# A change to a kernel

A Trainium2 kernel in raw Bass. Each change is traced through the code before it is run; then its result is given, and at the end why.

## The inputs

The reference program's inputs, by name, type and shape:

~~~text
x: float32 [3125, 64]
src: int32 [53125]
dst: int32 [53125]
edge_attr_32: float32 [53125, 32]
edge_type_3: int32 [53125]
edge_weight: float32 [53125]
L0_gnn_eps: float32 [3]
L0_gnn_W1: float32 [3, 64, 64]
L0_gnn_b1: float32 [3, 64]
L0_gnn_g1: float32 [3, 64]
L0_gnn_be1: float32 [3, 64]
L0_gnn_W2: float32 [3, 64, 64]
L0_gnn_b2: float32 [3, 64]
L0_gnn_g2: float32 [3, 64]
L0_gnn_be2: float32 [3, 64]
L0_gnn_bn_g: float32 [3, 64]
L0_gnn_bn_be: float32 [3, 64]
L1_gnn_W1: float32 [96, 128]
L1_gnn_b1: float32 [128]
L1_gnn_W2: float32 [128, 64]
L1_gnn_b2: float32 [64]
L1_gnn_W3: float32 [128, 128]
L1_gnn_b3: float32 [128]
L1_gnn_W4: float32 [128, 64]
L1_gnn_b4: float32 [64]
L2_gnn_Wl: float32 [64, 64]
L2_gnn_bl: float32 [64]
L2_gnn_Wa: float32 [32, 1]
L2_gnn_ba: float32 [1]
L2_gnn_Wd: float32 [64, 64]
L2_gnn_bd: float32 [64]
L2_gnn_Wf: float32 [192, 1]
L2_gnn_bf: float32 [1]
L3_gnn_weight: float32 [3, 64, 64]
L3_gnn_gamma: float32 [64]
L3_gnn_beta: float32 [64]
~~~

## The kernel

This version passes the check below. Parts that the changes do not touch are left out, as marked.

~~~python
import math
from contextlib import ExitStack, contextmanager
import concourse.bass as bass
from concourse import mybir
from concourse.alu_op_type import AluOpType as ALU
F32 = mybir.dt.float32
I32 = mybir.dt.int32
BF16 = mybir.dt.bfloat16
F16 = mybir.dt.float16
U16 = mybir.dt.uint16
ACT = mybir.ActivationFunctionType
AX = mybir.AxisListType.X
N = 3125
C = 64
E_EDGES = 53125
FE = 32
# ... lines 17 to 20 left out
WIN = 32
NP_, NT = 125, 25
BANK = 512
STEP = BANK - WIN
NB = -(-N // STEP)
HALF = 8
BODY = 2 * HALF
T_GIVEN = -(-E_EDGES // (TILE * BODY)) * BODY
BLOCKS = -(-N // WIN)
T_SORTED = -(-(T_GIVEN + BLOCKS) // BODY) * BODY
CH = 4
NCH = -(-NT // CH)
# ... lines 33 to 42 left out
SLOTS = 128
SB = NT + 1
BLOCK_ROWS = SLOTS * SB
REC = 4 + FE
# ... lines 47 to 52 stand in the diff
TOTALS = 1
CELLS = TOTALS + NT + 1
SQUARED = N_CONSTS + NT // 5
DST_HOT = SQUARED + NT // 5
PIECES = 3
YP = PIECES * C + 4
# ... lines 59 to 65 left out
class Chain:
    def __init__(self, eng, sem):
        self.eng, self.sem, self.n, self.i = eng, sem, 0, None
# ... lines 69 to 76 left out
    def loop(self, rounds, per):
        before = self.n
        with self.eng.Fori(0, rounds) as i:
            self.i, self.per = i, per
            yield i
            assert self.n == before + per, (self.n - before, per)
        self.i, self.n = None, before + per * rounds
class Carver:
    def __init__(self, whole, at=0):
        self.whole, self.at = whole, at
    def __call__(self, shape, dt=F32):
        each = math.prod(shape[1:])
        words = -(-each * (2 if dt in (BF16, F16, U16) else 4) // 32) * 8
        got = self.whole[0:shape[0], self.at:self.at + words]
        self.at += words
        assert self.at <= self.whole.shape[1], self.at
        if dt != F32:
            got = got.bitcast(dt)
        got = got[:, 0:each]
        if len(shape) > 2:
            names = [f"d{k}" for k in range(1, len(shape))]
            got = got.rearrange(f"p ({' '.join(names)}) -> p {' '.join(names)}",
                                **{n: k for n, k in zip(names, shape[1:])})
        return got
class Edges:
    def __init__(self, t, ch, src, dst, rel, wgt, dst_t, attr):
        self.t, self.ch, self.nc, self.rounds = t, ch, t // ch, t // BODY
        self.src, self.dst, self.rel, self.wgt, self.dst_t, self.attr = src, dst, rel, wgt, dst_t, attr
        assert self.nc * ch == t and ch % 4 == 0 and ch <= 128 and self.nc <= 6
# ... lines 106 to 109 left out
def build(nc, I, out):
    def dram(name, shape, dt=F32):
        return nc.dram_tensor(name, shape, dt, kind="Internal").ap()
    recs = dram("recs", [NT * BLOCK_ROWS + SLOTS, REC])
# ... lines 114 to 122 left out
    gin_tab = [dram(f"gin_tab{k}", [N, C]) for k in range(2)]
    edge_tab = dram("edge_tab", [N, HID])
    att_tab = dram("att_tab", [N, ROW2])
    va_tab = dram("va_tab", [N + WIN, 2 * HEADS])
# ... lines 127 to 132 stand in the diff
        TM = T_SORTED
        ident = sb("ident", [128, 128])
        iota_f = sb("iota_f", [128, 128])
        pidx_i = sb("pidx_i", [128, 5], I32)
# ... lines 137 to 156 left out
        xt_rows = sb("xt_rows", [C + 2, N])
        xn = sb("xn", [NP_, NT, C])
        yn = sb("yn", [NP_, NT, C])
        agg = sb("agg", [128, N])
        y1 = sb("y1", [128, N + WIN])
# ... lines 162 to 166 left out
        arena = sb("arena", [128, ARENA])
        iota_i = sb("iota_i", [128, 128], I32)
# ... lines 169 to 175 left out
        flag = sb("flag", [1, 1], I32)
        keep = Carver(arena)
# ... lines 178 to 180 left out
        block_at = keep([128, NT])
        slot_row = keep([128, T_GIVEN], I32)
        rec_at = keep.at
        rec_in = keep([128, T_GIVEN, REC])
        rest_at = keep.at
        rk = Carver(arena, rest_at)
        src_r, dst_r, dst_n, dst_w = (rk([128, T_GIVEN], I32) for _ in range(4))
        tile_no = rk([128, T_GIVEN], I32)
        src_blk, dst_blk, test, rank_f = (rk([128, T_GIVEN]) for _ in range(4))
        rank_i, high_i = (rk([128, T_GIVEN], I32) for _ in range(2))
        src_h, dst_h = (rk([128, T_GIVEN], F16) for _ in range(2))
        oh_src, oh_dst = (rk([128, NT, T_GIVEN], F16) for _ in range(2))
        rk1 = Carver(y1)
        run_f, run_i = rk1([NT, T_GIVEN + 1]), rk1([NT, T_GIVEN], I32)
        run16, pick = rk1([NT, T_GIVEN], F16), rk1([NT, NT, 128], F16)
# ... lines 196 to 198 left out
        broken, trash, limit = rk([128, 4]), rk([128, 1]), rk([NT, NT])
        padding = rk([128, SB * REC])
        sh = Carver(arena, rest_at)
        recd = [sh([128, SB * REC]) for _ in range(2)]
# ... lines 203 to 212 left out
        yp = [agg[0:NP_, 0:NT * YP // 2].bitcast(BF16).rearrange("p (i f) -> p i f", f=YP), None]
        attr_t = [[attr_t0[:, 0:4 * SLOTS], attr_t0[:, 4 * SLOTS:7 * SLOTS]],
                  [agg[:, N - 4 * SLOTS:N], y1[:, N - 3 * SLOTS:N]]]
        z_all = yn
        tail = Carver(arena, sh.at)
# ... lines 218 to 223 stand in the diff
        yp[1] = y1[0:NP_, 0:NT * YP // 2].bitcast(BF16).rearrange("p (i f) -> p i f", f=YP)
        adj_end = ring.at
        e1_at = Carver(arena, rec_at)
        px = e1_at([NP_, NT, PIECES, HID], BF16)
# ... lines 228 to 230 left out
        assert e1_at.at <= rest_at
        e2_at = Carver(arena, rest_at)
# ... lines 233 to 240 left out
        p3 = e2_at([NP_, NT, PIECES, ROW2], BF16)
        assert e2_at.at >= sh.at
        pre = [e2_at([128, 4 * HID]) for _ in range(2)]
        low_end, high_end = e1_at.at, e2_at.at
        ln1_sq = y1[0:NP_, 0:13 * C].rearrange("p (i f) -> p i f", f=C)
        px_rest = [y1[0:NP_, 13 * C + 4 * HID * k:13 * C + 4 * HID * (k + 1)] for k in range(2)]
        m_act = [y1[:, k * CH * NP_:(k + 1) * CH * NP_] for k in range(2)]
        ln_sq = y1[0:NP_, 2 * CH * NP_:2 * CH * NP_ + CH * C].rearrange("p (i f) -> p i f", f=C)
        between = Carver(arena, low_end)
# ... lines 250 to 252 left out
        assert between.at <= rest_at
        at1 = Carver(arena, rec_at)
# ... lines 255 to 259 left out
        assert at1.at <= low_end
        row_s, row_d = src_row
        at1 = Carver(arena, e1_in0_at)
        huc.append(at1([128, SB, UW]))
        hot32 += [at1([128, 4, 128]) for _ in range(2)]
        assert at1.at <= e1_in0_at + SB * HID
        at1 = Carver(arena, e1_in0_at + SB * HID)
        hot_st = [at1([128, SB * SLOTS], BF16)]
        hot_dt[0] = at1([128, SB * SLOTS], BF16)
        assert at1.at == src_hot_at
        ln3_sq = Carver(arena, at1.at)([NP_, NT, C])
        hot_st.append(at1([128, SB * SLOTS], BF16))
        huc.append(at1([128, SB, UW]))
        at_agg = Carver(agg)
# ... lines 274 to 276 left out
        ROW = C + HEADS
# ... lines 278 to 281 left out
        peak3 = [at1([NP_, PIECES, HEADS]) for _ in range(2)]
        num_t = at1([C + HEADS, NP_])
        assert at1.at <= p3_at
        at1 = Carver(arena, high_end - 2 * 4 * HID)
# ... lines 286 to 288 left out
        at2 = Carver(y1)
        xmsg = [at2([128, HALF, ROW]) for _ in range(3)]
        PICK = PIECES * HEADS + 1
# ... lines 292 to 294 left out
        rl = Carver(arena, rec_at)
# ... lines 296 to 335 left out
        dst_tm = trio[:, :, :, :, :].bitcast(I32).rearrange("p a h k w -> p (a h k w)")[:, 0:6 * TILE]\
            .rearrange("p (c n) -> p c n", n=TILE)
        row2 = late[0:1, 0:2 * N].rearrange("p (a n) -> p a n", a=2)
        su = late[:, 0:HEADS * TM].rearrange("p (t k) -> p t k", k=HEADS)
        wtv = late[:, HEADS * TM:].rearrange("p (t k) -> p t k", k=2 * HEADS)
        q_row = late[0:1, HEADS * TM:HEADS * TM + N + WIN]
# ... lines 342 to 345 left out
        rcp_all = late[:, N:2 * N]
# ... lines 347 to 351 left out
        smax = y1[0:HEADS, :]
# ... lines 353 to 355 left out
        def bank(b, n=BANK, off=0):
            return ps[:, b * BANK + off:b * BANK + off + n]
        START = ("rank_in", "padded", "params", "consts", "dve", "ranked", "counted", "flag", "filed0", "filed1")
# ... lines 359 to 361 left out
        def sem(name):
            if name in sems:
                return sems[name]
            if name not in branch_sems:
                if len(branch_sems) == len(by_branch):
                    by_branch.append(ctx.enter_context(nc.semaphore(f"branch{len(by_branch)}")))
                branch_sems[name] = by_branch[len(branch_sems)]
            return branch_sems[name]
# ... lines 370 to 383 left out
        V, A, M = nc.vector, nc.scalar.activation, nc.tensor.matmul
# ... lines 385 to 391 left out
            return bass.ds(i * BODY + h * HALF, HALF)
        def sp_start(sp):
            for to, of in ((src_r, "src_e"), (dst_r, "dst_e"), (dst_n, "dst_next"), (dst_w, "dst_far")):
# ... lines 395 to 401 stand in the diff
                     (wgin[:, 0:3, :], I["L0_gnn_W1"].rearrange("l a b -> a l b")),
                     (wgin[:, 3:6, :], I["L0_gnn_W2"].rearrange("l a b -> a l b")),
                     (w1a, I["L1_gnn_W1"][0:C, :]), (w1b[0:FE, :], I["L1_gnn_W1"][C:C + FE, :]),
# ... lines 405 to 410 left out
            sp.wait_ge(sem("consts"), N_CONSTS)
            loads += [(wz[FE * k:FE * k + FE, HID * k:HID * k + HID], I["L1_gnn_W1"][C:C + FE, :]) for k in range(4)]
            assert len(loads) == N_LOADS
# ... lines 414 to 420 stand in the diff
        def sp_quarter(sp, q):
            sp.dma_start(rec_in[:, q * QUARTER:(q + 1) * QUARTER, :],
                         I["rec_e"][:, q * QUARTER:(q + 1) * QUARTER, :]).then_inc(sem(f"rec_in{q}"), 16)
        def pool_start(pool):
# ... lines 425 to 429 left out
            g.iota(tile_no, pattern=[[1, T_GIVEN]], base=0, channel_multiplier=0).then_inc(sem("consts"), 1)
            g.memset(strip, 0.0).then_inc(sem("consts"), 1)
            pool.wait_ge(sem("consts"), 6)
            g.memset(padding.bitcast(I32).rearrange("p (j f) -> p j f", f=REC)[:, :, 0:2], FAR)\
# ... lines 434 to 443 left out
        def dve_min_max(dve, chain, E):
            d = dst_tm[0:E.ch, 0:E.nc, :]
            near = work[0:E.ch, 0, 0:E.nc, :]
            V.scalar_tensor_tensor(out=near, in0=d, scalar=float(FAR), in1=d, op0=ALU.is_lt,
# ... lines 448 to 450 left out
            chain(V.tensor_reduce(span[0:E.ch, 0:E.nc], near, AX, ALU.max))
            chain(V.tensor_tensor(span[0:E.ch, 0:E.nc], span[0:E.ch, 0:E.nc], base_f[0:E.ch, 0:E.nc],
                                  ALU.subtract))
            chain(V.tensor_scalar(base_f[0:E.ch, 0:E.nc], base_f[0:E.ch, 0:E.nc], float(N - 1), None,
# ... lines 455 to 458 left out
        def dve_start(dve, chain):
            dve.wait_ge(sem("consts"), 8)
            V.tensor_copy(iota_f[:, :], iota_i[:, :]).then_inc(sem("dve"), 1)
# ... lines 462 to 469 left out
            for mask, n, c in ((jmask, WIN, 1), (kmask, HEADS, 2), (m4, 4, 3), (sel4, NT, 4)):
                V.tensor_scalar(mask[:, :], iota_f[:, 0:n], pidx_f[:, c:c + 1], None, ALU.is_equal)
            V.tensor_copy(iota16[:, :], iota_f[:, :])
            V.tensor_scalar(lower16, iota_f[:, :], pidx_f[:, 0:1], None, ALU.is_gt)
            chain(V.tensor_scalar(trash, pidx_f[:, 0:1], float(NT * BLOCK_ROWS), None, ALU.add))
            dve_rank(dve, chain)
        def dve_folds(dve, chain):
# ... lines 477 to 486 left out
            chain(V.tensor_tensor(fpq[:, 1:2], prm[0:C, P_WF + 1:P_WF + 2], prm[0:C, P_WF + 2:P_WF + 3],
                                  ALU.subtract))
            for k, of in ((0, fold[:, 2:5, :].rearrange("p a b -> p (a b)")), (9, prm[0:C, P_BNB:P_BNB + 3])):
                n = of.shape[1]
                chain(V.tensor_tensor(tabn[0:C, 1, k * C:(k + n) * C].rearrange("p (a b) -> p a b", b=C),
                                      ident[0:C, 0:C].unsqueeze(1).to_broadcast([C, n, C]),
                                      of.unsqueeze(2).to_broadcast([C, n, C]), ALU.mult))
# ... lines 494 to 498 left out
        def dve_rank(dve, chain):
            V.memset(strip[:, NT - 1:NT], 1.0)
            V.memset(run_f[:, 0:1], 0.0)
            dve.wait_ge(sem("rank_in"), 64)
            for to, of in ((src_blk, src_r), (dst_blk, dst_r)):
                V.tensor_scalar(to, of, -float(NP_ // 2), 1.0 / NP_, ALU.add, ALU.mult).then_inc(sem("dve"), 1)
                chain.n += 1
            for step in (MAGIC, -MAGIC):
                dve.wait_ge(sem("dve"), chain.n)
                for to in (src_blk, dst_blk):
# ... lines 509 to 511 left out
            V.tensor_scalar(dst_h, dst_blk, float(NT), None, ALU.min).then_inc(sem("dve"), 1)
            chain.n += 1
            chain(V.tensor_copy(src_h, src_blk))
            for k in range(NT):
                V.tensor_scalar(oh_src[:, k, :], src_h, float(k), None, ALU.is_equal).then_inc(sem("ranked"), 1)
            dve.wait_ge(sem("consts"), N_CONSTS)
            dve.wait_ge(sem("counted"), TOTALS)
            chain(V.tensor_tensor_scan(run_f[:, 1:T_GIVEN + 1], zeros[0:NT, 0:T_GIVEN], bank(7, T_GIVEN)[0:NT, :],
                                       0.0, ALU.add, ALU.add))
            chain(V.tensor_copy(run_i, run_f[:, 0:T_GIVEN]))
            chain(V.tensor_scalar(run_i, run_i, 255, None, ALU.bitwise_and))
            V.tensor_copy(run16, run_i).then_inc(sem("ranked"), 1)
            dve_places(dve, chain)
            chain(V.memset(broken, 0.0))
            chain(V.tensor_tensor(test, dst_r, dst_n, ALU.is_gt))
            chain(V.tensor_reduce(broken[:, 0:1], test, AX, ALU.max))
            chain(V.tensor_tensor(test, dst_r, dst_w, ALU.is_ge))
# ... lines 529 to 537 stand in the diff
            chain(V.tensor_tensor(four, bank(0, 4 * NT)[0:4 * NT, :].rearrange("p (k j) -> p k j", j=4),
                                  m4[0:4 * NT, :].unsqueeze(1).to_broadcast([4 * NT, NT, 4]), ALU.mult))
            V.tensor_reduce(test[0:4 * NT, 128:128 + NT], four, AX, ALU.add).then_inc(sem("ranked"), 1)
            dve.wait_ge(sem("counted"), CELLS + 1)
            chain(V.tensor_tensor(test[0:NT, 0:NT], bank(0, NT, 256)[0:NT, :], limit, ALU.is_gt))
            V.tensor_reduce(broken[0:NT, 3:4], test[0:NT, 0:NT], AX, ALU.max).then_inc(sem("ranked"), 1)
# ... lines 544 to 546 left out
        def rank_bank(k):
            return bank(1 + k % 6, T_GIVEN)
        def dve_places(dve, chain):
            for k in range(NT):
                dve.wait_ge(sem("counted"), TOTALS + k + 1)
                V.copy_predicated(rank_f, oh_src[:, k, :].bitcast(U16), rank_bank(k)).then_inc(sem("ranked"), 1)
                dve.wait_ge(sem("ranked"), RUNS + k + 1)
            chain(V.tensor_copy(rank_i, rank_f))
            chain(V.tensor_scalar(high_i, rank_i, 7, None, ALU.logical_shift_right))
            chain(V.tensor_scalar(high_i, high_i, 1, None, ALU.bitwise_and))
            chain(V.tensor_scalar(rank_i, rank_i, SLOTS - 1, None, ALU.bitwise_and))
            chain(V.tensor_tensor(test, src_blk, dst_blk, ALU.is_equal))
            chain(V.tensor_tensor(test, test, high_i, ALU.mult))
# ... lines 560 to 570 stand in the diff
            for k in range(NT):
                ins = A(oh_dst[:, k, :], dst_h, ACT.Square, bias=iota_f[:, k:k + 1], scale=-1.0)
                if k % 5 == 4:
# ... lines 574 to 578 left out
        def pe_start(pe):
            for k in range(NT):
                pe.wait_ge(sem("ranked"), k + 1)
                ins = M(bank(7, T_GIVEN)[0:NT, :], strip[:, NT - 1 - k:2 * NT - 1 - k], oh_src[:, k, :], start=k == 0,
                        stop=k == NT - 1)
            ins.then_inc(sem("counted"), 1)
            for k in range(NT):
                if k == 0:
                    pe.wait_ge(sem("consts"), N_CONSTS)
                    pe.wait_ge(sem("ranked"), RUNS)
                if k >= 6:
                    pe.wait_ge(sem("ranked"), RUNS + k - 5)
# ... lines 591 to 593 left out
            src_by_quarter, dst_by_quarter = (oh.rearrange("p k (j u) -> p (k j) u", u=QUARTER) for oh in (oh_src, oh_dst))
            for u in range(QUARTER):
                ins = M(bank(0, 4 * NT)[0:4 * NT, :], dst_by_quarter[:, :, u], src_by_quarter[:, :, u], start=u == 0,
                        stop=u == QUARTER - 1, skip_group_check=True)
            ins.then_inc(sem("counted"), 1)
            pe.wait_ge(sem("ranked"), PLACES + 1)
            M(bank(0, NT, 256)[0:NT, :], sel4[0:4 * NT, :], test[0:4 * NT, 128:128 + NT], start=True, stop=True)\
                .then_inc(sem("counted"), 1)
            pe.wait_ge(sem("ranked"), PLACES + 2)
            M(bank(7, 4, 128)[0:1, :], ones[:, 0:1], broken, start=True, stop=True).then_inc(sem("counted"), 1)
        def sp_edges(sp, E):
            for to, of in ((src_i[:, 0:E.t], E.src), (dst_i[:, 0:E.t], E.dst), (rel_i[:, 0:E.t], E.rel),
                           (wgt[:, 0:E.t], E.wgt)):
                sp.dma_start(to, of).then_inc(sem("edges_in"), 16)
        def dve_edges(dve, chain, E):
            ch = E.ch
            b = base_f[0:ch, 0:E.nc]
            chain(V.tensor_scalar(bank_from[0:ch, 0:NB - 1], iota_f[0:ch, 1:NB], float(STEP), None, ALU.mult))
# ... lines 612 to 617 left out
            chain(V.scalar_tensor_tensor(out=off_f[0:ch, 0:E.nc], in0=off_f[0:ch, 0:E.nc], scalar=float(WIN),
# ... lines 619 to 625 left out
            for c in range(E.nc):
# ... lines 627 to 630 left out
                chain(V.tensor_tensor(dst_loc[:, at], dst_i[:, at], bank(c, ch), ALU.subtract))
            with dve.Fori(0, E.rounds) as i:
                at = bass.ds(i * BODY, BODY)
                V.tensor_tensor(onehot[:, at, :], dst_loc[:, at].unsqueeze(2).to_broadcast([TILE, BODY, WIN]),
                                iota_f[:, 0:WIN].unsqueeze(1).to_broadcast([TILE, BODY, WIN]), ALU.is_equal)\
                    .then_inc(sem("onehot_ready"), 1)
            V.scalar_tensor_tensor(out=rel_i[:, 0:E.t], in0=rel_i[:, 0:E.t], scalar=float(N),
# ... lines 638 to 684 left out
        def dve_norm(dve, chain, q, after=None, base=None):
# ... lines 686 to 951 left out
        def sp_gin(sp, E):
            sp.wait_ge(sem("weights_made"), 7)
            for to, of in ((w3_rows[C:C + 1, :], b23[:, :]), (watt[C + 1:C + 2, :], batt[:, :]),
                           (xt_rows[C + 1:C + 2, :], ones[0:NT, 0:NP_])):
                sp.dma_start(to, of).then_inc(sem("rows_in"), 16)
# ... lines 957 to 1196 left out
        def sp_att_tables(sp, E):
# ... lines 1198 to 1202 left out
            sp.dma_start(va_tab[N:N + WIN, :], I["nought"][:, 0:2 * HEADS]).then_inc(sem("va_tail"), 16)
# ... lines 1204 to 1457 left out
        def dve_soft(dve, chain, E):
# ... lines 1459 to 1495 left out
            for c in range(NCH):
                n = chunk(c)
                dve.wait_ge(sem("o_tr"), c + 1)
                got = bank(c % 2, n * (C + HEADS))[0:NP_, :].rearrange("p (a b) -> p a b", b=C + HEADS)
# ... lines 1500 to 1589 left out
        def dve_rel(dve, chain, E):
            dve.wait_ge(sem("back_ev"), 3 * NCH)
            chain(V.tensor_reduce(bnst[:, 0:1], xt[:, :], AX, ALU.add))
            V.tensor_scalar(bnst[:, 1:2], bnst[:, 0:1], -1.0 / N, None, ALU.mult).then_inc(sem("bn_mean"), 1)
# ... lines 1594 to 1623 left out
        def sp_rel(sp, E):
            for c in range(NCH):
                sp.wait_ge(sem("rel_ev"), sum(1 for cc, _ in PAIRS if cc <= c))
# ... lines 1627 to 1635 left out
        def sp_out(sp, base=6, parts=PARTS):
# ... lines 1637 to 1654 left out
        at_blk, first, held, before, full = (rest[:, 840 + k:841 + k] for k in range(5))
# ... lines 1656 to 1659 left out
        def dve_sort(dve, chain):
# ... lines 1661 to 1670 left out
            with chain.loop(BLOCKS, 13) as i:
# ... lines 1672 to 1676 left out
                chain(V.tensor_scalar(full, bank(0, 1, 1), float(TILE - 1), None, ALU.add))
# ... lines 1678 to 1686 left out
            chain(V.tensor_scalar(spare, pidx_f[:, 0:1], float(T_SORTED * TILE), None, ALU.add))
            chain(V.tensor_scalar(member, blk, float(FAR // WIN), spare, ALU.is_equal, ALU.mult))
# ... lines 1689 to 1718 left out
        def act_sort(act):
# ... lines 1720 to 1724 left out
            with act.Fori(0, T_GIVEN // HALF) as i:
# ... lines 1726 to 1728 left out
                for f, of in enumerate((src_i, dst_i, rel_i)):
                    A(rec_i[:, :, f], of[:, eight], ACT.Copy).then_inc(sem("rec_cols"), 1)
# ... lines 1731 to 1741 left out
            act.wait_ge(sem("attr_back"), T_SORTED // HALF + 1)
            act.wait_ge(sem("attr_stored"), 16 * (T_SORTED // HALF + 1))
            act.sem_inc(sem("dst_back"), 1)
# ... lines 1745 to 1753 stand in the diff
                sp.dma_start(to, I[of]).then_inc(sem("edges_in"), 16)
            sp.wait_ge(sem("empty_ready"), 1)
            with sp.Fori(0, T_SORTED // HALF + 1) as i:
                sp.dma_start(records[bass.ds(i * (HALF * TILE), HALF * TILE), :]
                             .rearrange("(k p) f -> p k f", p=TILE), empty).then_inc(sem("emptied"), 16)
            with sp.Fori(0, T_GIVEN // HALF) as i:
# ... lines 1760 to 1762 left out
            sp.wait_ge(sem("rec_free"), T_GIVEN // HALF + 1)
# ... lines 1764 to 1775 left out
        def pool_sort(pool):
            g = nc.gpsimd
            pool.wait_ge(sem("fb_start"), 1)
            g.memset(src_i[:, T_GIVEN:TM + BODY], 0).then_inc(sem("fb_consts"), 1)
            g.memset(rel_i[:, T_GIVEN:TM + BODY], 0).then_inc(sem("fb_consts"), 1)
            g.memset(rows[:, :, :, C:C + 1], 1.0).then_inc(sem("fb_consts"), 1)
            pool.wait_ge(sem("emptied"), 16 * (T_SORTED // HALF + 1))
            with pool.Fori(0, T_GIVEN // HALF) as i:
# ... lines 1784 to 1836 left out
            pe_rel(pe, E)
        def last_tile(d):
            return min((83 * d + 103) // 5, T_GIVEN - 1)
# ... lines 1840 to 1861 stand in the diff
                        in_=rec_in[:, t, :], in_offset=None).then_inc(sem(f"filed{c % 2}"), 16)
        AHEAD_FROM = 7
        OPEN = 4
# ... lines 1865 to 1884 left out
        def sp_shadow(sp):
            for q in range(1, 4):
                sp_quarter(sp, q)
            sp.wait_ge(sem("weights_made"), 7)
# ... lines 1889 to 1895 stand in the diff
            for d in range(NT):
                if d < NT - 1:
                    sp_e1(sp, d, 0)
# ... lines 1899 to 1929 left out
        def adj_landed(l, b):
            if l == 1:
                return 16 * (b // NA + 1)
# ... lines 1933 to 1941 stand in the diff
                sp.dma_start(recd[d % 2], block_rows(d)).then_inc(sem(f"block_in{d % 2}"), 16)
        def sp_block_out(sp, d):
            if d < NT - 1:
# ... lines 1945 to 1951 left out
        def sp_e1(sp, d, half):
            a, b = ((0, 16), (16, SB))[half]
            sp.wait_ge(sem("e1_made"), 8 * d + ((4, 8) if d < NT - 1 else (4, 7))[half])
            sp.dma_start(e1_out[d][:, a * HID:b * HID], e1_buf[:, a * HID:b * HID])\
                .then_inc(sem(f"e1_stored{half}"), 16)
# ... lines 1957 to 1967 stand in the diff
                if 2 <= step <= NT + 1:
                    dve_z(dve, chain, 0, step - 2)
                if 2 <= step < NT:
                    d = step
                    dve.wait_ge(sem(f"adj_stored{d % 2}"), 16 * (d // 2))
                    dve.wait_ge(sem("z_mm"), d - 1)
                    for g in range(2):
# ... lines 1975 to 1980 stand in the diff
                if 1 <= step <= NT:
                    d = step - 1
# ... lines 1983 to 2000 left out
                if step == LN1_AT + 4:
                    ln1_end(dve, chain, 0)
# ... lines 2003 to 2017 stand in the diff
            V.scalar_tensor_tensor(out=ids[:, 2, :], in0=got_i[:, :, 2], scalar=128.0, in1=ids[:, 1, :],
                                   op0=ALU.mult, op1=ALU.add)
            V.tensor_copy(w_all[:, d, :], got[:, :, 3]).then_inc(sem("ids_made"), 1)
# ... lines 2021 to 2030 left out
        def dve_hot(d, a, b):
            wide = [128, b - a, SLOTS // 2, 2]
            steps = iota16.rearrange("p (n t) -> p n t", t=2).unsqueeze(1).to_broadcast(wide)
            for kind, to in ((1, hot_s), (0, hot_d)):
                ins = V.tensor_tensor(to[d % 2][:, a:b, :].rearrange("p j (n t) -> p j n t", t=2), steps,
                                      twice[d % 2][:, kind, a:b, :].unsqueeze(2).to_broadcast(wide), ALU.is_equal)
            return ins
# ... lines 2038 to 2043 stand in the diff
                d = step
                if d < NT - 1:
                    pe.wait_ge(sem("attr_turned"), 2 * d + 1)
                    if d:
                        pe.wait_ge(sem("e1_made"), 8 * d)
# ... lines 2049 to 2065 left out
                if d < NT - 1:
                    pe.wait_ge(sem("e1_made"), 8 * d + 4)
                    pe_e1_half(pe, d, 1)
                if d < NT:
# ... lines 2070 to 2075 stand in the diff
                    wait_cast(pe, d, 6)
                    pe_turn(pe, d + 1, 1)
                for l in range(3):
                    pe_tail(pe, l, step)
                for l in (1, 2):
                    if 26 * l - 1 <= step < 26 * l - 1 + OPEN:
# ... lines 2082 to 2084 left out
                        if l == 1:
                            pe.wait_ge(sem("attr_turned"), 2 * NT)
                            pe.wait_ge(sem("e1_made"), 8 * (NT - 1))
# ... lines 2088 to 2112 left out
        def wait_cast(engine, d, g):
            if d >= 2 and g < 2:
                engine.wait_ge(sem("adj_cast"), 2 * (d - 2) + g + 1)
            else:
                engine.wait_ge(sem("adj_made"), casts(d, g))
        def wait_cast_block(engine, d):
            wait_cast(engine, d, 1)
            wait_cast(engine, d, 6)
        def att_t(d, g):
            return attr_t[d % 2][g // 4][:, g % 4 * SLOTS:(g % 4 + 1) * SLOTS]
        def pe_turn(pe, d, part):
            pe.wait_ge(sem("ids_made"), d + 1)
            pe.wait_ge(sem("attr_packed"), d + 1)
# ... lines 2126 to 2145 left out
        def pe_e1_half(pe, d, half):
            for g in (range(4), range(4, 7))[half]:
                for r in range(min(4, SB - 4 * g)):
                    rows = slice(FE * r, FE * r + FE)
                    ins = M(bank(r, HID, (g - 4 * half) * HID), att_t(d, g)[rows, :],
# ... lines 2151 to 2157 stand in the diff
                .then_inc(sem("attr_packed"), 1)
        def act_turned(act, d):
            if d >= 2:
# ... lines 2161 to 2179 left out
        def act_e1_half(act, d, half):
# ... lines 2181 to 2184 left out
            for r in range(4):
                n = len(e1_slots(half, r))
                A(to[:, r:r + 4 * n - 3:4, :], bank(r, n * HID).rearrange("p (j h) -> p j h", h=HID), ACT.Copy)\
                    .then_inc(sem("e1_made"), 1)
        def pe_e1_last(pe):
            d = NT - 1
            for g, js in enumerate(groups(d)):
                if g >= 2:
                    pe.wait_ge(sem("e1_made"), 8 * d + g - 1)
# ... lines 2194 to 2196 left out
        def act_e1_last(act):
            d = NT - 1
            for g, js in enumerate(groups(d)):
# ... lines 2200 to 2202 left out
                A(e1_buf[:, 4 * g * HID:(4 * g + len(js)) * HID], bank(4 + g % 2, HID * len(js)), ACT.Copy)\
                    .then_inc(sem("e1_made"), 1)
# ... lines 2205 to 2262 left out
        def dve_z(dve, chain, l, p):
            got = z_bank(l, p)[0:NP_, :]
# ... lines 2265 to 2331 left out
        def act_mid(act, l, i, c):
            act.wait_ge(sem("y_left"), (l + 1) * NCH + i + 1)
            A(y_parts(l, c)[:, :, C:2 * C], y_rest[:, 0:chunk(c), :], ACT.Copy).then_inc(sem("y_mid"), 1)
        def dve_left(dve, l, i, c):
            dve.wait_ge(sem("y_high"), (l + 1) * NCH + i + 1)
            V.tensor_tensor(y_rest[:, 0:chunk(c), :], y_bank(l, i, c), y_parts(l, c)[:, :, 0:C], ALU.subtract)\
                .then_inc(sem("y_left"), 1)
        def dve_low(dve, l, i, c):
            n = (l + 1) * NCH + i
            dve.wait_ge(sem("y_mid"), n + 1)
            V.tensor_tensor(y_parts(l, c)[:, :, 2 * C:3 * C], y_rest[:, 0:chunk(c), :], y_parts(l, c)[:, :, C:2 * C],
                            ALU.subtract).then_inc(sem("y_low"), 1)
# ... lines 2344 to 2423 left out
        def sp_edge2(sp):
            sp.wait_ge(sem("deg_stored"), 16)
            sp.wait_ge(sem("e1_made"), 8 * (NT - 1) + 7)
# ... lines 2427 to 2465 left out
        def pe_px_turn(pe, i):
            c = ORDER1[i]
            pe.wait_ge(sem("xn_ready"), next(k for k, (a, b) in enumerate(PARTS1) if a <= tiles(c)[0] < b) + 1)
# ... lines 2469 to 2501 left out
        def dve_px_left(dve, i):
            dve.wait_ge(sem("tab_high"), i + 1)
            V.tensor_tensor(px_left(i), px_bank(i), px[:, px_at(i), 0, :], ALU.subtract).then_inc(sem("tab_left"), 1)
# ... lines 2505 to 2582 left out
        def dve_split(dve, bank_of, high, mid, low, left):
            for c in range(NCH):
                at = slice(c * CH, c * CH + chunk(c))
                dve.wait_ge(sem("tab_high"), c + 1)
                V.tensor_tensor(left(c), bank_of(c), high(at), ALU.subtract).then_inc(sem("tab_left"), 1)
                dve.wait_ge(sem("tab_mid"), c + 1)
                V.tensor_tensor(low(at), left(c), mid(at), ALU.subtract).then_inc(sem("tab_low"), 1)
# ... lines 2590 to 2734 left out
        def tables_att(dve, d):
# ... lines 2736 to 2740 left out
            V.tensor_scalar(hot_st[d % HS], row_s, pidx_f[:, 0:1], None, ALU.is_equal).then_inc(sem("rows_hot"), 1)
# ... lines 2742 to 2931 left out
        def pool_attention(pool):
            g = nc.gpsimd
            for step in range(1, NT + 5):
# ... lines 2935 to 2938 left out
                if step <= NT:
# ... lines 2940 to 2942 left out
                    g.tensor_tensor(second, first, hi(first), ALU.subtract).then_inc(sem("sel_left"), 1)
                    pool.wait_ge(sem("sel_left"), d + 1)
                    g.tensor_tensor(third, second, hi(second), ALU.subtract).then_inc(sem("sel_made"), 1)
        def dve_attention(dve, chain):
# ... lines 2947 to 2964 left out
            for step in range(NT + 5):
# ... lines 2966 to 3007 left out
                if 2 <= step <= NT + 1:
# ... lines 3009 to 3013 left out
                    got = bank(3, PICK * SB)[0:NP_, :].rearrange("p (j q) -> p j q", q=PICK)
# ... lines 3015 to 3022 left out
                    V.tensor_tensor(third, second, hi(second), ALU.subtract).then_inc(sem("peak_made"), 1)
# ... lines 3024 to 3034 left out
                if 0 <= m - 1 < NT:
                    d = m - 1
                    got = bank(6 + d % 2, ROW, 256)[0:NP_, :]
# ... lines 3038 to 3047 left out
                if 2 <= step <= NT + 1:
# ... lines 3049 to 3053 left out
                    V.tensor_tensor(over, alpha[d % 4], over, ALU.subtract).then_inc(sem("over_made"), 1)
# ... lines 3055 to 3185 left out
        def dve_rel2(dve, chain):
# ... lines 3187 to 3197 left out
            for n in range(len(PAIRS)):
# ... lines 3199 to 3212 left out
                if n == len(PAIRS) - 2:
                    dve.wait_ge(sem("back_ev"), 3 * NCH)
                    chain(V.tensor_reduce(bnst[:, 0:1], bn_sum[:, :], AX, ALU.add))
                    V.tensor_scalar(bnst[:, 1:2], bnst[:, 0:1], -1.0 / N, None, ALU.mult).then_inc(sem("bn_mean"), 1)
# ... lines 3217 to 3378 left out
def lay_out(inputs):
# ... lines 3380 to 3385 left out
    for at, name in ((P_B1, "L0_gnn_b1"), (P_G1, "L0_gnn_g1"), (P_BE1, "L0_gnn_be1"), (P_B2, "L0_gnn_b2"),
                     (P_G2, "L0_gnn_g2"), (P_BE2, "L0_gnn_be2"), (P_BNG, "L0_gnn_bn_g"),
                     (P_BNB, "L0_gnn_bn_be")):
# ... lines 3389 to 3391 left out
    for at, name in ((P_BL, "L2_gnn_bl"), (P_BD, "L2_gnn_bd"),
                     (P_GAMMA, "L3_gnn_gamma"), (P_BETA, "L3_gnn_beta")):
# ... lines 3394 to 3408 left out
    got = {
# ... lines 3410 to 3421 left out
        got[name] = a[name]
    return got
def kernel(**inputs):
# ... lines 3425 to 3433 left out
    got = run_bass_kernel_spmd(nc, [arrays], core_ids=[0])
    return np.asarray(got.results[0]["out"])
~~~

## The check

Each version is built for the chip and then run in the instruction-level simulator with its race detector on. The run must end, and the outputs must be finite and agree with the reference within bounds. A version can fail by a data race, a semaphore race, a deadlock, NaN or inf, wrong values, a read of memory that it has not written, or a refusal by the build. The simulator fills memory that was never written with NaN and refuses most reads of bytes that still belong to an earlier tile.

## Change 1, to the kernel above

~~~diff
--- before.py
+++ after.py
@@ -47,6 +47,9 @@
 QUARTER = T_GIVEN // 4
 CHUNK = 13
 FIRST = 5
+BY_PE = 4
+SKIPPED = {4: 4, 5: 6, 6: 7, 8: 10}[BY_PE]
+PAD_ID = 4096.0
 MAGIC = 12582912.0
 RUNS = NT + 1
 PLACES = RUNS + NT + 1
@@ -127,6 +130,10 @@
     rel_tab = dram("rel_tab", [RELS * N, C])
     oh_stash = dram("oh_stash", [T_SORTED // HALF * TILE, HALF * WIN])
     stash = dram("stash", [T_SORTED // HALF * TILE, HALF, C])
+    def first_of_pe(d):
+        return max(0, math.ceil(16.6 * d - 3.5))
+    def last_of_pe(d):
+        return int(16.6 * d + 20.1)
     with ExitStack() as ctx:
         def sb(name, shape, dt=F32):
             return ctx.enter_context(nc.sbuf_tensor(name, shape, dt))
@@ -218,6 +225,14 @@
         z_raw = [tail([NP_, PIECES * C]) for _ in range(2)]
         y_rest = tail([NP_, CH, C])
         h_buf = [tail([C, CH * NP_]), tabn[0:C, 1, 0:CH * NP_]]
+        low_tiles, turned_at = SKIPPED * CHUNK, Carver(y1)
+        far_tiles = last_of_pe(BY_PE - 1) + 1 - low_tiles
+        far_rec = tail([128, far_tiles, REC])
+        spread = [turned_at([128, SB, REC]) for _ in range(2)]
+        ranks_hot = [turned_at([128, SLOTS]) for _ in range(2)]
+        key_bin, key_rank = (turned_at([128, low_tiles + far_tiles]) for _ in range(2))
+        rank_steps = turned_at([128, SLOTS])
+        assert turned_at.at <= N - 3 * SLOTS
         ring = Carver(arena, rec_at)
         adj_in = [ring([128, NT, SLOTS], BF16) for _ in range(NA)]
         assert ring.at <= rest_at
@@ -395,7 +410,7 @@
                 sp.dma_start(to, I[of]).then_inc(sem("rank_in"), 16)
             sp.dma_start(rec_in[:, 0:QUARTER, :], I["rec_e"][:, 0:QUARTER, :]).then_inc(sem("padded"), 16)
             sp.wait_ge(sem("consts"), 7)
-            for d in range(FIRST):
+            for d in range(BY_PE, BY_PE + FIRST):
                 sp.dma_start(block_rows(d), padding).then_inc(sem("padded"), 16)
             loads = [(prm[:, :], I["params"]), (xt[:, :], I["x_t"]),
                      (xn[:, :, :], I["x"].rearrange("(i p) c -> p i c", p=NP_)),
@@ -414,7 +429,7 @@
             for to, of in loads:
                 sp.dma_start(to, of).then_inc(sem("params"), 16)
             sp.wait_ge(sem("rank_in"), 64)
-            for d in range(FIRST, NT):
+            for d in range(BY_PE + FIRST, NT):
                 sp.dma_start(block_rows(d), padding).then_inc(sem("rank_in"), 16)
         def block_rows(d):
             return recs[d * BLOCK_ROWS:(d + 1) * BLOCK_ROWS, :].rearrange("(p j) f -> p (j f)", j=SB)
@@ -529,9 +544,10 @@
             chain(V.tensor_reduce(broken[:, 1:2], test, AX, ALU.max))
             chain(V.scalar_tensor_tensor(out=test, in0=dst_h, scalar=16.6, in1=tile_no, op0=ALU.mult,
                                          op1=ALU.subtract))
+            chain(V.tensor_scalar(test, test, 8.3, None, ALU.add))
             chain(V.tensor_tensor(test, test, test, ALU.mult))
             chain(V.tensor_reduce(broken[:, 2:3], test, AX, ALU.max))
-            chain(V.tensor_scalar(broken[:, 2:3], broken[:, 2:3], 20.7 * 20.7, None, ALU.is_gt))
+            chain(V.tensor_scalar(broken[:, 2:3], broken[:, 2:3], 11.75 * 11.75, None, ALU.is_gt))
             chain(V.tensor_scalar(limit, ident[0:NT, 0:NT], float(SLOTS), float(SLOTS), ALU.mult, ALU.add))
             dve.wait_ge(sem("counted"), CELLS)
             four = test[0:4 * NT, 0:4 * NT].rearrange("p (k j) -> p k j", j=4)
@@ -560,11 +576,16 @@
             chain(V.tensor_scalar(rank_f, src_blk, -1.0, float(NT), ALU.mult, ALU.add))
             chain(V.tensor_tensor(rank_f, rank_f, test, ALU.mult))
             chain(V.tensor_tensor(rank_f, rank_f, src_blk, ALU.add))
-            chain(V.scalar_tensor_tensor(out=rank_f, in0=dst_blk, scalar=float(BLOCK_ROWS), in1=rank_f, op0=ALU.mult,
+            chain(V.scalar_tensor_tensor(out=test, in0=dst_blk, scalar=float(BLOCK_ROWS), in1=rank_f, op0=ALU.mult,
                                          op1=ALU.add))
-            chain(V.scalar_tensor_tensor(out=rank_f, in0=rank_i, scalar=float(SB), in1=rank_f, op0=ALU.mult,
+            chain(V.scalar_tensor_tensor(out=test, in0=rank_i, scalar=float(SB), in1=test, op0=ALU.mult,
                                          op1=ALU.add))
-            V.tensor_scalar(slot_row, rank_f, trash, None, ALU.min).then_inc(sem("ranked"), 1)
+            V.tensor_scalar(slot_row, test, trash, None, ALU.min).then_inc(sem("ranked"), 1)
+            dve.wait_ge(sem("ranked"), PLACES)
+            near = low_tiles + far_tiles
+            chain(V.tensor_copy(key_bin, rank_f[:, 0:near]))
+            chain(V.scalar_tensor_tensor(out=key_rank, in0=dst_blk[:, 0:near], scalar=float(SLOTS), in1=rank_i[:, 0:near],
+                                         op0=ALU.mult, op1=ALU.add))
         def act_start(act):
             act.wait_ge(sem("consts"), N_CONSTS)
             act.wait_ge(sem("ranked"), 1)
@@ -1745,9 +1766,9 @@
         def sp_sort(sp):
             sp.wait_ge(sem("counted"), CELLS + 2)
             sp.wait_ge(sem("padded"), 16 * FIRST + 16)
-            sp.wait_ge(sem("rank_in"), 64 + 16 * (NT - FIRST))
+            sp.wait_ge(sem("rank_in"), 64 + 16 * (NT - BY_PE - FIRST))
             for k in range(2):
-                sp.wait_ge(sem(f"filed{k}"), 16 * CHUNK * len(range(k, QUARTER // CHUNK, 2)))
+                sp.wait_ge(sem(f"filed{k}"), 16 * CHUNK * len([c for c in range(SKIPPED, QUARTER // CHUNK) if c % 2 == k]))
             sp.sem_inc(sem("fb_start"), 1)
             for to, of in ((src_i[:, 0:T_GIVEN], "src_e"), (dst_i[:, 0:T_GIVEN], "dst_e"),
                            (rel_i[:, 0:T_GIVEN], "rel_e"), (wgt[:, 0:T_GIVEN], "wgt_e")):
@@ -1840,22 +1861,24 @@
         def last_chunk(d):
             return last_tile(d) // CHUNK
         def last_padded():
-            return next(c for c in range(NT) if (c * CHUNK + CHUNK - 1 + 20.7) / 16.6 >= FIRST)
+            return next(c for c in range(NT) if (c * CHUNK + CHUNK - 1 + 20.7) / 16.6 >= BY_PE + FIRST)
         def groups(d):
             return [range(4 * g, min(4 * g + 4, SB)) for g in range(7)]
         def sb_tiles(g):
             return range(4 * g, min(4 * g + 4, NT))
+        def filed_by(c):
+            return 16 * CHUNK * ((c - SKIPPED) // 2 + 1)
         def pool_records(pool, part):
             if part == 0:
                 pool.wait_ge(sem("ranked"), PLACES)
                 pool.wait_ge(sem("padded"), 16 * FIRST + 16)
-            for c in (range(QUARTER // CHUNK), range(QUARTER // CHUNK, T_GIVEN // CHUNK))[part]:
+            for c in (range(SKIPPED, QUARTER // CHUNK), range(QUARTER // CHUNK, T_GIVEN // CHUNK))[part]:
                 if part:
                     pool.wait_ge(sem(f"rec_in{((c + 1) * CHUNK - 1) // QUARTER}"), 16)
-                elif c == last_padded():
-                    pool.wait_ge(sem("rank_in"), 64 + 16 * (NT - FIRST))
-                if c >= 2:
-                    pool.wait_ge(sem(f"filed{c % 2}"), 16 * CHUNK * (c // 2))
+                if c == last_padded():
+                    pool.wait_ge(sem("rank_in"), 64 + 16 * (NT - BY_PE - FIRST))
+                if c >= SKIPPED + 2:
+                    pool.wait_ge(sem(f"filed{c % 2}"), filed_by(c - 2))
                 for t in range(c * CHUNK, (c + 1) * CHUNK):
                     nc.gpsimd.indirect_dma_start(
                         out=recs, out_offset=bass.IndirectOffsetOnAxis(ap=slot_row[:, t:t + 1], axis=0),
@@ -1889,7 +1912,7 @@
             for to, of in ((w3_rows[C:C + 1, :], b23[:, :]), (watt[C + 1:C + 2, :], batt[:, :]),
                            (xt_rows[C + 1:C + 2, :], ones[0:NT, 0:NP_]), (w1a_rows[C + 1:C + 2, :], I["b1_row"])):
                 sp.dma_start(to, of).then_inc(sem("rows_in"), 16)
-            sp.wait_ge(sem("rank_in"), 64 + 16 * (NT - FIRST))
+            sp.wait_ge(sem("rank_in"), 64 + 16 * (NT - BY_PE - FIRST))
             sp_block_in(sp, 0)
             sp_block_in(sp, 1)
             ahead = 0
@@ -1933,9 +1956,9 @@
             top = max(e for e in range(NT) if e % NA == b % NA)
             return 16 * (top // NA + 1 + (top - b) // NA)
         def sp_block_in(sp, d):
-            if d < NT:
-                for c in range(max(0, last_chunk(d) - 1), last_chunk(d) + 1):
-                    sp.wait_ge(sem(f"filed{c % 2}"), 16 * CHUNK * (c // 2 + 1))
+            if BY_PE <= d < NT:
+                for c in range(max(SKIPPED, last_chunk(d) - 1), last_chunk(d) + 1):
+                    sp.wait_ge(sem(f"filed{c % 2}"), filed_by(c))
                 if d >= 2:
                     sp.wait_ge(sem("ids_made"), d - 1)
                     sp.wait_ge(sem("attr_packed"), d - 1)
@@ -1957,11 +1980,12 @@
         def dve_shadow(dve, chain):
             chain(V.tensor_scalar(block_at, iota_f[:, 0:NT], float(NP_), None, ALU.mult))
             chain(V.tensor_scalar(eps1[:, :], prm[:, P_EPS:P_EPS + 3], 1.0, None, ALU.add))
-            for k in range(2):
-                chain(V.memset(yp[k][:, :, PIECES * C:YP], 1.0))
+            chain(V.memset(yp[0][:, :, PIECES * C:YP], 1.0))
             for c in range(NCH):
                 dve_left(dve, -1, c, c)
                 dve_low(dve, -1, c, c)
+            dve_far_records(dve, chain)
+            dve_file(dve, chain, 0)
             dve_ids(dve, chain, 0)
             dve_hots(dve, chain, 0)
             for step in range(STEPS):
@@ -1975,6 +1999,8 @@
                         dve.wait_ge(sem("adj_mm"), 7 * d + g + 1)
                         V.tensor_copy(adj[d % 2][:, 4 * g:4 * g + 4, :].rearrange("p s n -> p (s n)"),
                                       bank(4 + g, 4 * SLOTS)).then_inc(sem("adj_cast"), 1)
+                if step + 1 < BY_PE:
+                    dve_file(dve, chain, step + 1)
                 if step + 1 < NT:
                     dve_ids(dve, chain, step + 1)
                     dve_hots(dve, chain, step + 1)
@@ -2003,15 +2029,68 @@
                 if step == PX_AT + 1:
                     for k in range(3):
                         ln1_head(chain, 1, k)
+        def tiles_by_pe(d):
+            return range(first_of_pe(d), last_of_pe(d) + 1)
+        def filed_tiles(d):
+            return sum(len(tiles_by_pe(e)) for e in range(d))
+        def dve_far_records(dve, chain):
+            dve.wait_ge(sem("padded"), 16 * FIRST + 16)
+            of = rec_in.bitcast(I32)
+            chain(V.tensor_copy(far_rec[:, :, 3:REC], rec_in[:, low_tiles:low_tiles + far_tiles, 3:REC]))
+            chain(V.tensor_scalar(far_rec[:, :, 0:2], of[:, low_tiles:low_tiles + far_tiles, 0:2], -PAD_ID, None, ALU.add))
+            chain(V.tensor_copy(far_rec[:, :, 2:3], of[:, low_tiles:low_tiles + far_tiles, 2:3]))
+            chain(V.tensor_scalar(rec_in[:, 0:low_tiles, 0:2], of[:, 0:low_tiles, 0:2], -PAD_ID, None, ALU.add))
+            chain(V.tensor_copy(rec_in[:, 0:low_tiles, 2:3], of[:, 0:low_tiles, 2:3]))
+        def dve_file(dve, chain, d):
+            chain(V.tensor_scalar(rank_steps, iota_f[:, :], float(SLOTS * d), None, ALU.add))
+            bins = iota_f[:, 0:SB].unsqueeze(2).to_broadcast([128, SB, REC])
+            for n, t in enumerate(tiles_by_pe(d), filed_tiles(d)):
+                if n >= 2:
+                    dve.wait_ge(sem("file_mm"), n - 1)
+                of = rec_in[:, t, :] if t < low_tiles else far_rec[:, t - low_tiles, :]
+                V.tensor_scalar(ranks_hot[n % 2], rank_steps, key_rank[:, t:t + 1], None, ALU.is_equal)
+                V.scalar_tensor_tensor(out=spread[n % 2], in0=bins, scalar=key_bin[:, t:t + 1],
+                                       in1=of.unsqueeze(1).to_broadcast([128, SB, REC]), op0=ALU.is_equal,
+                                       op1=ALU.mult).then_inc(sem("file_made"), 1)
+        def pe_file(pe, d):
+            if d == 0:
+                pe.wait_ge(sem("y_left"), NCH)
+            else:
+                pe.wait_ge(sem("e1_made"), 8 * d)
+            all_of = tiles_by_pe(d)
+            for n, t in enumerate(all_of, filed_tiles(d)):
+                pe.wait_ge(sem("file_made"), n + 1)
+                for k in range(2):
+                    ins = M(bank(k, SB // 2 * REC), ranks_hot[n % 2],
+                            spread[n % 2][:, SB // 2 * k:SB // 2 * (k + 1), :].rearrange("p j f -> p (j f)"),
+                            start=t == all_of[0], stop=t == all_of[-1])
+                ins.then_inc(sem("file_mm"), 1)
+        def act_file(act, d):
+            act.wait_ge(sem("file_mm"), filed_tiles(d + 1))
+            if d >= 2:
+                act.wait_ge(sem("ids_made"), d - 1)
+                act.wait_ge(sem("attr_packed"), d - 1)
+            n = SB // 2 * REC
+            for k in range(2):
+                A(recd[d % 2][:, n * k:n * (k + 1)], bank(k, n), ACT.Copy).then_inc(sem("file_read"), 1)
+        def wait_block(engine, d):
+            if d < BY_PE:
+                engine.wait_ge(sem("file_read"), 2 * d + 2)
+            else:
+                engine.wait_ge(sem(f"block_in{d % 2}"), 16 * ((d - BY_PE) // 2 + 1))
         def dve_ids(dve, chain, d):
-            dve.wait_ge(sem(f"block_in{d % 2}"), 16 * (d // 2 + 1))
+            wait_block(dve, d)
             if d >= 2:
                 dve.wait_ge(sem("turned"), 2 * (d - 1))
             got = recd[d % 2].rearrange("p (j f) -> p j f", f=REC)
-            got_i = recd[d % 2].bitcast(I32).rearrange("p (j f) -> p j f", f=REC)
+            got_i = (recd[d % 2] if d < BY_PE else recd[d % 2].bitcast(I32)).rearrange("p (j f) -> p j f", f=REC)
             ids = idt[d % 2]
-            at = -float(NP_ * d)
-            V.tensor_tensor(ids[:, 1, 0:NT], got_i[:, 0:NT, 0], block_at, ALU.subtract)
+            at = -float(NP_ * d) + (PAD_ID if d < BY_PE else 0.0)
+            if d < BY_PE:
+                V.scalar_tensor_tensor(out=ids[:, 1, 0:NT], in0=got[:, 0:NT, 0], scalar=PAD_ID, in1=block_at,
+                                       op0=ALU.add, op1=ALU.subtract)
+            else:
+                V.tensor_tensor(ids[:, 1, 0:NT], got_i[:, 0:NT, 0], block_at, ALU.subtract)
             V.tensor_scalar(ids[:, 1, NT:SB], got_i[:, NT:SB, 0], at, None, ALU.add)
             chain(V.tensor_scalar(ids[:, 0, :], got_i[:, :, 1], at, 511.0, ALU.add, ALU.min))
             chain(V.tensor_scalar(ids[:, 1, :], ids[:, 1, :], 511.0, None, ALU.min))
@@ -2038,6 +2117,7 @@
         def pe_shadow(pe):
             for c in range(NCH):
                 pe_y(pe, -1, c, c)
+            pe_file(pe, 0)
             pe_turn(pe, 0, 0)
             pe_turn(pe, 0, 1)
             for step in range(STEPS):
@@ -2070,6 +2150,8 @@
                     pe_adjacency(pe, d, 6)
                 if 1 <= d <= NT:
                     pe_z(pe, 0, d - 1, range(Z_CUTS[1], NT))
+                if d + 1 < BY_PE:
+                    pe_file(pe, d + 1)
                 if d + 1 < NT:
                     wait_cast(pe, d, 5)
                     pe_turn(pe, d + 1, 0)
@@ -2151,7 +2233,9 @@
                             wz[rows, r * HID:(r + 1) * HID], start=True, stop=True, skip_group_check=True)
             ins.then_inc(sem("e1_mm"), 1)
         def act_pack(act, d):
-            act.wait_ge(sem(f"block_in{d % 2}"), 16 * (d // 2 + 1))
+            if d < BY_PE:
+                act_file(act, d)
+            wait_block(act, d)
             act.wait_ge(sem("turned"), 2 * d)
             A(attc.rearrange("p (j f) -> p j f", f=FE),
               recd[d % 2].rearrange("p (j f) -> p j f", f=REC)[:, :, 4:REC], ACT.Copy)\
~~~

### Trace

1. Hunks in order.
- Constants: BY_PE=4, SKIPPED=4, PAD_ID=4096.
- Tile ranges `first_of_pe` and `last_of_pe`.
- New SBUF: `far_rec` in the arena tail; `spread`, `ranks_hot`, `key_bin`, `key_rank`, `rank_steps` on `y1`.
- Padding DMAs start at block 4 (`padded`, `rank_in`).
- The `broken` bound is recentred.
- `rank_f` is kept, the row number moves to `test`, and the keys are made.
- `sp_sort` counts; `pool_records` starts at chunk 4; `filed_by`.
- `sp_block_in` and `block_in` are renumbered.
- The memset of `yp[1]` is dropped.
- `dve_far_records`, `dve_file`, `pe_file` (banks 0 and 1), `act_file`, with `file_made`, `file_mm`, `file_read`.
- `dve_ids` gets a float form; `act_pack` calls `act_file`.

2. Shapes. T_GIVEN is 416, QUARTER 104, so there are 32 chunks of 13. `low_tiles` is 52 and `last_of_pe(3)` is int(69.9)=69, so `far_tiles` is 18. Block ranges are 0..20, 14..36, 30..53 and 47..69: 21, 23, 24 and 23 tiles, 91 in all. `far_rec` index 69-52=17 is its last.

3. Can an edge of block d lie outside its tiles? The check allows |16.6d+8.3-t| up to 11.75, so t runs from 16.6d-3.45 to 16.6d+20.05, inside ceil(16.6d-3.5)..int(16.6d+20.1). Padding edges clamp to 25 in tile 415 and give 8.3. A block averages 2125 edges or 16.6 tiles, so 3.45 tiles of slack stay at each side.

4. Could block 4 lose records by skipping chunks 0..3? Its first possible tile is 63 and the skip ends at 51. Chunks 4 and 5 still scatter some block-3 rows to DRAM, which nothing printed reads.

5. Pads. "padded" covers blocks 4..8 plus the first quarter, 16*5+16. `last_padded` solves 13c+32.7 >= 149.4, c=9, now reached in part 1 because `elif` became `if`. Chunk 8 ends at tile 116, whose block is at most 7. The second set is 16 DMAs, matching NT-BY_PE-FIRST=16.

6. `filed` counts. Chunk 4 raises filed0 to 208, chunk 5 filed1 to 208, chunk 6 waits `filed_by(4)`=208 and ends at 416. For d=4, `last_tile` is 87, chunk 6, so SP waits filed1>=208 and filed0>=416. In `sp_sort`, two chunks of each parity give 416 each. These agree. Any use of `filed` in lines 1865 to 1884 is unprinted.

7. `test` now holds the row number; does a later write to it overtake `slot_row`? `dve.wait_ge(sem("ranked"), PLACES)` follows; the count is 25+1+25+1=52=PLACES. The two key writes are chained.

8. Keys on `y1`. `spread` takes 1872 words, `ranks_hot` 256, keys 144, `rank_steps` 128: 2400, below N-384=2741, where `attr_t[1][1]` starts. `key_bin` at word 2128 overlies `pick` (1048..2648), which PE reads. DVE has by then waited `counted` for all NT placement matmuls, so those reads are over.

9. Values. Row = block*BLOCK_ROWS + rank*SB + bin and `(p j) f` gives partition=rank, column=bin, as `ranks_hot` and `spread` build it. Each product is one record times 1. Columns 0..2 are converted from integer to float first, so PE never multiplies integer bit patterns. An empty slot is 0 and reads as 4096 after PAD_ID: minus block_at at most 3000 leaves 1096, clamped to 511. The destination column gives at least 4096-375, also clamped. Relation, weight and attributes are 0.

10. `rec_in` is changed in place for tiles 0..51 only. Pool reads tiles from 52 on, SP loads other quarters, and DVE waited "padded", which includes the first quarter. The element map is identical, input to output, so halves do not cross.

11. Double buffers. DVE waits `file_mm` n-1 before rewriting buffer n%2; PE increments after the second matmul of tile n. `ranks_hot` has no increment, but the following `spread` on the FIFO vector queue carries it. The first matmul is covered because matmuls complete in program order, as the Trainium skill's TensorE page states.

12. PSUM. 13*36=468 fp32 fit one bank; `start` appears once per bank per block. Does block 0 write banks still read? PE waits `y_left` NCH. For d>=1 it waits `e1_made` 8d, the evacuation of banks 0..3. The next overwriting e1 half waits `attr_turned`, incremented by ACT after its file copies and pack if `act_turned` follows `act_pack`, as `pe_turn`'s wait on `attr_packed` requires.

13. `recd`. ACT waits `ids_made` and `attr_packed` >= d-1 before reuse, then `file_read` 2d+2 before its own read. Block 4 by DMA waits `ids_made`>=3 and `attr_packed`>=3, then uses block_in0=16. `recd[0]` overlays `src_r`; DVE finished ranking before `file_made`.

14. Deadlock? PE in step d issues e1 half 1 and adjacency 6, then `pe_file(d+1)` needing `e1_made` 8(d+1). DVE reaches `dve_file(step+1)` after its z and casts for the step. ACT waits for `file_mm` in `act_pack(d+1)`. If ACT packed d+1 before `act_e1_half(d, 1)` or before the casts, a cycle would close. ACT's step order is not printed, so no cycle is shown.

15. The dropped memset: `yp[1]` columns 192..195 are no longer set to 1. `yp[1]` lies over words 0..2449 of `y1`, so most of an early memset would be overwritten by `spread` anyway. The degree comes from the ones beside `yp[0]`, still set. `z_raw` holds only PIECES*C columns. Whether layer 1 reads the extra columns stands in unprinted `pe_z`. If it does, words 2448 and 2449 would be unwritten on high partitions. This stays open.

16. `far_rec` needs 648 words at the tail. Whether it overlies `padding`, still being read by the DMAs counted in `rank_in`, depends on unprinted sizes; the total cannot be formed.

17. Weighing. All printed counts, ranges and values close. The riskiest new accesses are `pe_file` on banks 0 and 1, closed by `pe.wait_ge(sem("e1_made"), 8 * d)`, and the ones of `yp[1]`. The residual risks are the ACT order, `yp[1]` and the `far_rec` overlay, none shown as a fault. The forecast is a pass, with a hang as the main alternative.

Verdict before the run: it passes the check (chance of passing: 66 in 100).

### Result

The version failed with a data race.

~~~text
RaceCondition: Single-core race (core 0)
WRITE(arena) without proper synchronization with prior op READ(arena) that updates rank_in to 320, but this WRITE only waited on rank_in >= 64. The prior op is SDMA packets on HWDGE queue of SP (qSPDynamicHW) engines 0,1,2,3,4,5,6,7,8,9,10,11,12,13,14,15 (#45 on engine 0).
Prior Instruction I-100 :  SP DMACopy out=[dt.float32@recs_set+2875392:[[936, 128], [1, 936]]] in=[dt.float32@arena_set+31880:[[35200, 128], [1, 936]]] queue=qSPDynamicHW mode=Copy oob_is_err=True cce_op=AluOpType.bypass single_packet=False ant_dge_precooked=True  update:S[rank_in]+=16
Current Instruction I-3723 : ACT Activation out=[dt.float32@arena_set+30312:[[35200, 128], [512, 4], [1, 128]]] in=[dt.float32@ps_set+1024:[[4096, 128], [1, 512]], 0, 1, 0] func=ActivationFunctionType.Copy  update:S[branch5]++1
~~~

## Trying a fix

I-100 is the last padding DMA: offset 2875392 is 24 blocks of 119808, it reads arena words 31880 to 32815, and it brings `rank_in` to 64+16*16=320. I-3723 is the r=2 copy of `act_e1_half`, from bank 2 into `e1_buf`, words 30312 to 31975, so 96 words of `padding` are overwritten. Before the change, SP waited for the full `rank_in`, then `sp_block_in(sp, 0)` ran, and ACT's `block_in0` wait carried that order. `if BY_PE <= d < NT:` and `wait_block` now take ACT through `file_read` instead, which knows only `rank_in` 64. ACT needs the full count before its first `e1_buf` write that touches `padding`. A wait at the head of `act_e1_half` supplies it without holding back block 0's filing. Blocks 4 to 8 are covered by DVE's `padded` wait.

~~~diff
--- before.py
+++ after.py
@@ -2263,4 +2263,6 @@
                     .then_inc(sem("adj_made"), 1)
         def act_e1_half(act, d, half):
+            if d == 0 and half == 0:
+                act.wait_ge(sem("rank_in"), 64 + 16 * (NT - BY_PE - FIRST))
             if d:
                 act.wait_ge(sem(f"e1_stored{half}"), 16 * d)
~~~

ACT now waits for 320, the total of four loads and 16 padding DMAs, so every read of `padding` ends before `e1_buf` is written. SP issues those DMAs without needing `e1_made`, so no cycle arises. No space changes. `far_rec` likely lies past the padding, since its tail starts after `sh`. A later fault may still show: ACT's step order, `yp[1]`, or an unprinted `filed` wait. A pass is more likely than not. Chance of passing: 77 in 100.

The patched version passed the check.

The run confirms that the one ACT wait is enough for the check; the patched version was not run on a chip. It cures the fault and keeps the on-chip filing. It gives up the overlap of block 0's first e1 copies with late padding DMAs. The wait could also stand in the printed loop `for r in range(4):`, before the r=2 copy. That `to` there is `e1_buf` stands in left-out lines and was inferred; the addresses in the message show the overlap whatever the name.

## Why change 1 failed

The rule, from the Trainium skill's DMA page, is that the full completion count, and no intermediate value of it, shows that a DMA is done, its source reads included. Before the change SP passed `sp.wait_ge(sem("rank_in"), 64 + 16 * (NT - FIRST))` before it issued block 0's load, and ACT inherited that.

On a chip a late padding DMA could store edge values as empty slots; that timing is not run.

The trace in hindsight. Step 5 counted the padding DMAs only as writers of `recs`; no step followed them as readers of `padding` against the writes of `e1_buf`. Step 16 did ask about those reads, but only against `far_rec`, and left it at "the total cannot be formed". Step 13 listed the waits of `recd` and noted that `recd[0]` overlays `src_r`, without listing what the removed `block_in` wait had carried to ACT.

The printed code shows the risk: `rk = Carver(arena, rest_at)` holds `padding`, and `sh = Carver(arena, rest_at)` reuses space from the same start. Where `e1_buf` is carved is not printed; its overlap with `padding` comes from the message. The counts that step 17 says close do close; its fault is that the accesses it calls riskiest and its list of residual risks leave out this lost wait.

The concerns of steps 14, 15 and 16 did not fail the check in the patched version, which leaves those lines unchanged.

To carry over. When a load through DRAM is replaced by an on-chip path, list every wait its issuing queue had passed, and check that later writers of re-carved memory are still ordered after every earlier access of those bytes that such a wait covered, DMA source reads included.
